# DLRM tower: one-hot numbering moved into the index conversion, one-hots built ahead across blocks, pair moves gathered on one queue, and MLP layer 1 re-interleaved with the Gram batches

A Trainium2 kernel in raw Bass, reviewed for correctness before it was run.

## The reference

~~~python
import numpy as np
import jax
import jax.numpy as jnp
def _softmax(x, axis=-1):
    return jax.nn.softmax(x, axis=axis)
def _gelu(x):
    return jax.nn.gelu(x, approximate=True)
def _silu(x):
    return jax.nn.silu(x)
def _sigmoid(x):
    return jax.nn.sigmoid(x)
def _layernorm(x, axis=-1, eps=1e-05):
    m = jnp.mean(x, axis=axis, keepdims=True)
    v = jnp.var(x, axis=axis, keepdims=True)
    return (x - m) / jnp.sqrt(v + eps)
def _scatter_add(tgt, idx, src, axis=0):
    return tgt.at[idx].add(src)
def _segment_sum(src, seg, n):
    return jax.ops.segment_sum(src, seg, n)
kernel_name = 'mk_dlrm_tower_d1_rec_r8_55c258'
def setup_inputs(seed: int=0):
    np.random.seed(seed)
    _w = jnp.asarray
    def _rec_inputs():
        import jax
        import jax.numpy as jnp
        _tk = jax.random.key(seed)
        ids = jnp.stack([jax.random.randint(jax.random.fold_in(_tk, 200 + f), (2048,), 0, v, jnp.int32) for f, v in enumerate([12500, 1250, 1000, 12500, 1250, 1250, 1000, 125000, 1000, 1000, 12500, 1000, 1250, 1000, 12500, 1000, 1250, 1000, 12500, 1000, 1000, 12500, 12500, 12500, 1250, 1250])], axis=1)
        tbl_0 = 0.05 * jax.random.normal(jax.random.fold_in(_tk, 500 + 0), (12500, 128), jnp.float32)
        tbl_1 = 0.05 * jax.random.normal(jax.random.fold_in(_tk, 500 + 1), (1250, 128), jnp.float32)
        tbl_2 = 0.05 * jax.random.normal(jax.random.fold_in(_tk, 500 + 2), (1000, 128), jnp.float32)
        tbl_3 = 0.05 * jax.random.normal(jax.random.fold_in(_tk, 500 + 3), (12500, 128), jnp.float32)
        tbl_4 = 0.05 * jax.random.normal(jax.random.fold_in(_tk, 500 + 4), (1250, 128), jnp.float32)
        tbl_5 = 0.05 * jax.random.normal(jax.random.fold_in(_tk, 500 + 5), (1250, 128), jnp.float32)
        tbl_6 = 0.05 * jax.random.normal(jax.random.fold_in(_tk, 500 + 6), (1000, 128), jnp.float32)
        tbl_7 = 0.05 * jax.random.normal(jax.random.fold_in(_tk, 500 + 7), (125000, 128), jnp.float32)
        tbl_8 = 0.05 * jax.random.normal(jax.random.fold_in(_tk, 500 + 8), (1000, 128), jnp.float32)
        tbl_9 = 0.05 * jax.random.normal(jax.random.fold_in(_tk, 500 + 9), (1000, 128), jnp.float32)
        tbl_10 = 0.05 * jax.random.normal(jax.random.fold_in(_tk, 500 + 10), (12500, 128), jnp.float32)
        tbl_11 = 0.05 * jax.random.normal(jax.random.fold_in(_tk, 500 + 11), (1000, 128), jnp.float32)
        tbl_12 = 0.05 * jax.random.normal(jax.random.fold_in(_tk, 500 + 12), (1250, 128), jnp.float32)
        tbl_13 = 0.05 * jax.random.normal(jax.random.fold_in(_tk, 500 + 13), (1000, 128), jnp.float32)
        tbl_14 = 0.05 * jax.random.normal(jax.random.fold_in(_tk, 500 + 14), (12500, 128), jnp.float32)
        tbl_15 = 0.05 * jax.random.normal(jax.random.fold_in(_tk, 500 + 15), (1000, 128), jnp.float32)
        tbl_16 = 0.05 * jax.random.normal(jax.random.fold_in(_tk, 500 + 16), (1250, 128), jnp.float32)
        tbl_17 = 0.05 * jax.random.normal(jax.random.fold_in(_tk, 500 + 17), (1000, 128), jnp.float32)
        tbl_18 = 0.05 * jax.random.normal(jax.random.fold_in(_tk, 500 + 18), (12500, 128), jnp.float32)
        tbl_19 = 0.05 * jax.random.normal(jax.random.fold_in(_tk, 500 + 19), (1000, 128), jnp.float32)
        tbl_20 = 0.05 * jax.random.normal(jax.random.fold_in(_tk, 500 + 20), (1000, 128), jnp.float32)
        tbl_21 = 0.05 * jax.random.normal(jax.random.fold_in(_tk, 500 + 21), (12500, 128), jnp.float32)
        tbl_22 = 0.05 * jax.random.normal(jax.random.fold_in(_tk, 500 + 22), (12500, 128), jnp.float32)
        tbl_23 = 0.05 * jax.random.normal(jax.random.fold_in(_tk, 500 + 23), (12500, 128), jnp.float32)
        tbl_24 = 0.05 * jax.random.normal(jax.random.fold_in(_tk, 500 + 24), (1250, 128), jnp.float32)
        tbl_25 = 0.05 * jax.random.normal(jax.random.fold_in(_tk, 500 + 25), (1250, 128), jnp.float32)
        _rk = jax.random.fold_in(_tk, 7)
        r_dense_features = -0.000520686 + 1.00062 * jax.random.normal(jax.random.fold_in(_rk, 101), (2048, 128), jnp.float32)
        W_top1 = 0.0405887 * jax.random.normal(jax.random.fold_in(_tk, 801), (607, 512), jnp.float32)
        W_top2 = 0.0441942 * jax.random.normal(jax.random.fold_in(_tk, 802), (512, 256), jnp.float32)
        W_top3 = 0.0625 * jax.random.normal(jax.random.fold_in(_tk, 803), (256, 1), jnp.float32)
        b_top1 = jnp.zeros((512,), jnp.float32)
        b_top2 = jnp.zeros((256,), jnp.float32)
        return (r_dense_features, ids, tbl_0, tbl_1, tbl_2, tbl_3, tbl_4, tbl_5, tbl_6, tbl_7, tbl_8, tbl_9, tbl_10, tbl_11, tbl_12, tbl_13, tbl_14, tbl_15, tbl_16, tbl_17, tbl_18, tbl_19, tbl_20, tbl_21, tbl_22, tbl_23, tbl_24, tbl_25, W_top1, b_top1, W_top2, b_top2, W_top3)
    r_dense_features, ids, tbl_0, tbl_1, tbl_2, tbl_3, tbl_4, tbl_5, tbl_6, tbl_7, tbl_8, tbl_9, tbl_10, tbl_11, tbl_12, tbl_13, tbl_14, tbl_15, tbl_16, tbl_17, tbl_18, tbl_19, tbl_20, tbl_21, tbl_22, tbl_23, tbl_24, tbl_25, W_top1, b_top1, W_top2, b_top2, W_top3 = _rec_inputs()
    def _L0_rec_setup():
        import jax, jax.numpy as jnp
        import numpy as np
        NUM_SPARSE = 26
        EMBED_DIM = 128
        BATCH = 2048
        key = jax.random.key(seed)
        k1, k2 = jax.random.split(key)
        dense_features = jax.random.normal(k1, (BATCH, EMBED_DIM), dtype=jnp.float32)
        sparse_features = jax.random.normal(k2, (BATCH, NUM_SPARSE, EMBED_DIM), dtype=jnp.float32)
        return {'dense_features': dense_features, 'sparse_features': sparse_features}
    _L0_rec_all = _L0_rec_setup()
    _L0_rec_in = {k: v for k, v in _L0_rec_all.items() if k in ()}
    del _L0_rec_all
    return {'r_dense_features': r_dense_features, 'ids': ids, 'tbl_0': tbl_0, 'tbl_1': tbl_1, 'tbl_2': tbl_2, 'tbl_3': tbl_3, 'tbl_4': tbl_4, 'tbl_5': tbl_5, 'tbl_6': tbl_6, 'tbl_7': tbl_7, 'tbl_8': tbl_8, 'tbl_9': tbl_9, 'tbl_10': tbl_10, 'tbl_11': tbl_11, 'tbl_12': tbl_12, 'tbl_13': tbl_13, 'tbl_14': tbl_14, 'tbl_15': tbl_15, 'tbl_16': tbl_16, 'tbl_17': tbl_17, 'tbl_18': tbl_18, 'tbl_19': tbl_19, 'tbl_20': tbl_20, 'tbl_21': tbl_21, 'tbl_22': tbl_22, 'tbl_23': tbl_23, 'tbl_24': tbl_24, 'tbl_25': tbl_25, 'W_top1': W_top1, 'b_top1': b_top1, 'W_top2': W_top2, 'b_top2': b_top2, 'W_top3': W_top3}
def reference(r_dense_features, ids, tbl_0, tbl_1, tbl_2, tbl_3, tbl_4, tbl_5, tbl_6, tbl_7, tbl_8, tbl_9, tbl_10, tbl_11, tbl_12, tbl_13, tbl_14, tbl_15, tbl_16, tbl_17, tbl_18, tbl_19, tbl_20, tbl_21, tbl_22, tbl_23, tbl_24, tbl_25, W_top1, b_top1, W_top2, b_top2, W_top3):
    import jax
    import jax.numpy as jnp
    def _L0_rec_ref(dense_features, sparse_features):
        import jax, jax.numpy as jnp
        import numpy as np
        NUM_SPARSE = 26
        EMBED_DIM = 128
        BATCH = 2048
        F = NUM_SPARSE + 1
        combined = jnp.concatenate([dense_features[:, None, :], sparse_features], axis=1)
        interactions = jnp.einsum('bfd,bgd->bfg', combined, combined)
        iu, ju = jnp.triu_indices(F, k=1)
        interactions_flat = interactions[:, iu, ju]
        return jnp.concatenate([dense_features, interactions_flat], axis=1)
    e = jnp.stack([tbl_0[ids[:, 0]], tbl_1[ids[:, 1]], tbl_2[ids[:, 2]], tbl_3[ids[:, 3]], tbl_4[ids[:, 4]], tbl_5[ids[:, 5]], tbl_6[ids[:, 6]], tbl_7[ids[:, 7]], tbl_8[ids[:, 8]], tbl_9[ids[:, 9]], tbl_10[ids[:, 10]], tbl_11[ids[:, 11]], tbl_12[ids[:, 12]], tbl_13[ids[:, 13]], tbl_14[ids[:, 14]], tbl_15[ids[:, 15]], tbl_16[ids[:, 16]], tbl_17[ids[:, 17]], tbl_18[ids[:, 18]], tbl_19[ids[:, 19]], tbl_20[ids[:, 20]], tbl_21[ids[:, 21]], tbl_22[ids[:, 22]], tbl_23[ids[:, 23]], tbl_24[ids[:, 24]], tbl_25[ids[:, 25]]], axis=1)
    z = _L0_rec_ref(r_dense_features, e)
    z = z.reshape(z.shape[0], -1)
    h = jnp.concatenate([z, r_dense_features], axis=1)
    h = jnp.maximum(h @ W_top1 + b_top1, 0.0)
    h = jnp.maximum(h @ W_top2 + b_top2, 0.0)
    y = h @ W_top3
    return y
_drawn_inputs = setup_inputs
def setup_inputs(seed=0):
    import zlib
    import numpy as np
    out = dict(_drawn_inputs(seed))
    spreads = {'b_top1': (0.0, 0.1), 'b_top2': (0.0, 0.1)}
    factors = {}
    for name, (base, spread) in spreads.items():
        noise = np.random.default_rng([zlib.crc32(name.encode()), seed]).standard_normal(out[name].shape)
        drawn = base * np.exp(spread * noise) if base else spread * noise
        out[name] = jnp.asarray(drawn.astype(out[name].dtype))
    for name, factor in factors.items():
        out[name] = (out[name] * factor).astype(out[name].dtype)
    return out
~~~

## The kernel before

This version passed the check below.

~~~python
import concourse.bass as bass
from concourse import mybir
from contextlib import ExitStack
F32 = mybir.dt.float32
F32R = mybir.dt.float32r
I32 = mybir.dt.int32
ALU = mybir.AluOpType
ACT = mybir.ActivationFunctionType
P = 128
TABLES = 26
FEATS = TABLES + 1
SELECTED = [2, 6, 8, 9, 11, 13]
GATHERED = [t for t in range(TABLES) if t not in SELECTED]
TILES = 16
BLOCKS = TILES // 2
N = 2 * P
SLOTS = 28
WIDE = 32
ROWS = 1 + len(GATHERED)
QUAD = 4
QUADS = -(-ROWS // QUAD)
SEL = len(SELECTED)
SEL_ROWS = 1000
CHUNK = 125
CHUNKS = SEL_ROWS // CHUNK
PAIRS = SEL // 2
ONE_HOTS = SEL * CHUNKS
RING = 16
GROUP = 4
BATCH = 4
BATCHES = P // (GROUP * BATCH)
COLS = SLOTS // GROUP
HALF = P // GROUP
H1, H2 = 512, 256
K1, K2 = H1 // P, H2 // P
KZ = COLS + 1
def dlrm(nc, x, ids, sel_ids, gathered_tables, selected_tables, w_dense, w_pairs, b1, w2, b2, w3, y):
    x_v = x.rearrange("(p t) d -> p t d", t=TILES)
    ids_v = ids.rearrange("(p t) f -> p t f", t=TILES)
    ctx = ExitStack()
    with ctx:
        def sb(name, shape, dt=F32):
            return ctx.enter_context(nc.sbuf_tensor(name, shape, dt))
        def pb(name, shape):
            return ctx.enter_context(nc.psum_tensor(name, shape, F32))
        def sem(name):
            return ctx.enter_context(nc.semaphore(name))
        idx = [sb(f"idx{i}", [P, TABLES], I32) for i in range(2)]
        rows = [sb(f"rows{i}", [P, ROWS, P]) for i in range(2)]
        et = sb("et", [P, 2, N, WIDE], F32R)
        table_hi = sb("table_hi", [CHUNK, SEL, CHUNKS, P], F32R)
        table_lo = sb("table_lo", [CHUNK, SEL, CHUNKS, P], F32R)
        sel_idx = sb("sel_idx", [CHUNK, SEL, N])
        row_no = sb("row_no", [CHUNK, CHUNKS])
        row_no_int = sb("row_no_int", [CHUNK, CHUNKS], I32)
        one_hot = sb("one_hot", [CHUNK, RING, N], F32R)
        w1 = sb("w1", [P, KZ + 1, H1])
        w2_sb = sb("w2_sb", [P, K1, H2])
        w3_sb = sb("w3_sb", [P, K2])
        b1_sb = sb("b1_sb", [P, K1])
        b2_sb = sb("b2_sb", [P, K2])
        y_sb = sb("y_sb", [P, TILES])
        ident = sb("ident", [P, P])
        work = sb("work", [P, SEL * CHUNKS * P])
        ends = [0]
        for size in (SLOTS * 2 * HALF, GROUP * KZ * 2 * HALF, K1 * N, K2 * N):
            ends.append(ends[-1] + size)
        assert ends[-1] <= SEL * CHUNKS * P
        gram = work[:, ends[0]:ends[1]].rearrange("p (g s) -> p g s", g=SLOTS)
        pairs = work[:, ends[1]:ends[2]].rearrange("p (i c s) -> p i c s", i=GROUP, c=KZ)
        h1 = work[:, ends[2]:ends[3]].rearrange("p (k n) -> p k n", k=K1)
        h2 = work[:, ends[3]:ends[4]].rearrange("p (k t b) -> p k t b", k=K2, t=2)
        ps_t = [pb(f"ps_t{i}", [P, QUAD, P]) for i in range(2)]
        ps_g = [pb(f"ps_g{i}", [P, BATCH, N]) for i in range(2)]
        ps_m = pb("ps_m", [P, K1, N])
        ps_2 = ps_m[:, 0:K2, :]
        ps_y = ps_m[:, K2, 0:2]
        weights_in = sem("weights_in")
        w1_ready = sem("w1_ready")
        ident_ready = sem("ident_ready")
        zeros_ready = sem("zeros_ready")
        row_no_ready = sem("row_no_ready")
        tables_in = [sem(f"tables_in{i}") for i in range(SEL)]
        tables_hi_ready = sem("tables_hi_ready")
        tables_ready = sem("tables_ready")
        idx_in = [sem(f"idx_in{i}") for i in range(2)]
        x_in = [sem(f"x_in{i}") for i in range(2)]
        gathered = [[sem(f"gathered{i}_{q}") for q in range(QUADS)] for i in range(2)]
        sel_idx_in = sem("sel_idx_in")
        sel_idx_ready = sem("sel_idx_ready")
        one_hot_ready = sem("one_hot_ready")
        one_hot_used = sem("one_hot_used")
        sel_hi = sem("sel_hi")
        sel_lo = sem("sel_lo")
        transposed = sem("transposed")
        et_hi = sem("et_hi")
        et_lo = sem("et_lo")
        gram_ready = sem("gram_ready")
        gram_half = sem("gram_half")
        gram_out = sem("gram_out")
        dense_ready = sem("dense_ready")
        pairs_in = [sem(f"pairs_in{i}") for i in range(GROUP)]
        layer1 = sem("layer1")
        h1_ready = sem("h1_ready")
        layer2 = sem("layer2")
        h2_ready = sem("h2_ready")
        layer3 = sem("layer3")
        y_ready = sem("y_ready")
        y_out = sem("y_out")
        def quad(q):
            return range(QUAD * q, min(QUAD * q + QUAD, ROWS))
        def quad_slots(part, par, q):
            return et[:, part, P * par:P * (par + 1), QUAD * q:QUAD * q + len(quad(q))].rearrange("p b f -> p f b")
        def sel_slots(part, k):
            return et[:, part, :, ROWS + 2 * k:ROWS + 2 * k + 2].rearrange("p b f -> p f b")
        def sel_bank(k):
            return ps_t[k % 2][:, :, :].rearrange("p q b -> p (q b)").rearrange("p (f b) -> p f b", f=2)
        def raw_table(i):
            return work[0:CHUNK, CHUNKS * P * i:CHUNKS * P * (i + 1)].rearrange("p (c d) -> p c d", c=CHUNKS)
        def gram_strip(par, m, i):
            s0 = HALF * par + BATCH * m
            return gram[32 * i:32 * i + 32, :, s0:s0 + BATCH].rearrange("p g s -> p s g")
        def diagonal(part, m, i):
            c = SLOTS * (GROUP * part + i)
            return ps_g[m % 2][32 * i:32 * i + 32, :, c:c + SLOTS]
        def move_strip(engine, n, i):
            engine.wait_ge(gram_out, 2 * BATCHES * (n + 1))
            for j in range(GROUP):
                engine.dma_start(pairs[32 * j:32 * j + 32, i, 0:COLS, :],
                                 gram[32 * i:32 * i + 32, COLS * j:COLS * (j + 1), :]).then_inc(pairs_in[i], 16)
        block = ctx.enter_context(nc.Block())
        @block.sync
        def _(sp):
            def load_tile(par, tile):
                sp.dma_start(idx[par][:, :], ids_v[:, bass.ds(tile, 1), :].rearrange("p t f -> p (t f)")).then_inc(idx_in[par], 16)
                sp.dma_start(rows[par][:, 0, :], x_v[:, bass.ds(tile, 1), :].rearrange("p t d -> p (t d)")).then_inc(x_in[par], 16)
            def load_sel_idx(n):
                src = sel_ids[bass.ds(n, 1), :, :].rearrange("n f b -> n (f b)").broadcast_to([CHUNK, SEL * N])
                sp.dma_start(sel_idx[:, :, :].bitcast(I32), src.rearrange("p (f b) -> p f b", f=SEL)).then_inc(sel_idx_in, 16)
            load_tile(0, 0)
            load_sel_idx(0)
            for i in range(SEL):
                sp.dma_start(raw_table(i), selected_tables[i].rearrange("(p c) d -> p c d", p=CHUNK)).then_inc(tables_in[i], 16)
            load_tile(1, 1)
            sp.dma_start(w1[:, 0:COLS, :], w_pairs).then_inc(weights_in, 16)
            sp.dma_start(w1[:, COLS:KZ + 1, :], w_dense).then_inc(weights_in, 16)
            sp.dma_start(w2_sb[:, :, :], w2.rearrange("(k p) n -> p k n", p=P)).then_inc(weights_in, 16)
            sp.dma_start(b1_sb[:, :], b1).then_inc(weights_in, 16)
            sp.dma_start(b2_sb[:, :], b2).then_inc(weights_in, 16)
            sp.dma_start(w3_sb[:, :], w3).then_inc(weights_in, 16)
            with sp.Fori(0, BLOCKS - 1) as n:
                sp.wait_ge(one_hot_ready, ONE_HOTS * (n + 1))
                load_sel_idx(n + 1)
                for par in range(2):
                    sp.wait_ge(transposed, QUADS * (2 * n + par + 1))
                    load_tile(par, 2 * n + 2 + par)
                for i in range(GROUP // 2):
                    move_strip(sp, n, i)
            for i in range(GROUP // 2):
                move_strip(sp, BLOCKS - 1, i)
            sp.wait_ge(y_ready, BLOCKS + 1)
            sp.dma_start(y.rearrange("(p t) o -> p (t o)", t=TILES), y_sb[:, :]).then_inc(y_out, 16)
            sp.wait_ge(y_out, 16)
        @block.gpsimd
        def _(pool):
            pool.memset(ident[:, :], 0.0).then_inc(ident_ready, 1)
            pool.wait_ge(ident_ready, 1)
            pool.affine_select(out=ident[:, :], in_=ident[:, :], compare_op=ALU.not_equal, fill=1.0,
                               base=0, pattern=[[-1, P]], channel_multiplier=1).then_inc(ident_ready, 1)
            pool.iota(row_no_int[:, :], pattern=[[1, CHUNKS]], base=0, channel_multiplier=CHUNKS).then_inc(row_no_ready, 1)
            def gather_tile(par, uses, freed):
                pool.wait_ge(idx_in[par], 16 * uses)
                pool.nop(nofuse=True)
                for q in range(QUADS):
                    if freed is not None:
                        pool.wait_ge(transposed, freed + q + 1)
                        pool.nop(nofuse=True)
                    for f in quad(q):
                        if f:
                            table = GATHERED[f - 1]
                            pool.indirect_dma_start(
                                rows[par][:, f, :], None, gathered_tables[f - 1],
                                bass.IndirectOffsetOnAxis(idx[par][:, table:table + 1], 0)).then_inc(gathered[par][q], 16)
            for par in range(2):
                gather_tile(par, 1, None)
            with pool.Fori(0, BLOCKS - 1) as m:
                for par in range(2):
                    gather_tile(par, m + 2, QUADS * (2 * m + par))
        @block.tensor
        def _(pe):
            def select(n):
                for c in range(ONE_HOTS):
                    k, f = c // (2 * CHUNKS), c // CHUNKS
                    if k >= 2 and c % (2 * CHUNKS) == 0:
                        pe.wait_ge(sel_lo, PAIRS * n + k - 1)
                    pe.wait_ge(one_hot_ready, ONE_HOTS * n + c + 1)
                    out = sel_bank(k)[:, f % 2, :]
                    nc.tensor.matmul(out, table_hi[:, f, c % CHUNKS, :], one_hot[:, c % RING, :],
                                     start=(c % CHUNKS == 0), stop=False)
                    nc.tensor.matmul(out, table_lo[:, f, c % CHUNKS, :], one_hot[:, c % RING, :],
                                     start=False, stop=(c % CHUNKS == CHUNKS - 1)).then_inc(one_hot_used, 1)
            def transpose_quad(n, par, q):
                if q == 0:
                    pe.wait_ge(x_in[par], 16 * (n + 1))
                pe.wait_ge(gathered[par][q], 16 * (len(quad(q)) - (q == 0)) * (n + 1))
                if q >= 2:
                    pe.wait_ge(et_lo, QUADS * (2 * n + par) + q - 1)
                elif par == 0 and q == 0:
                    pe.wait_ge(sel_lo, PAIRS * (n + 1))
                for f in quad(q):
                    last = nc.tensor.transpose(ps_t[q % 2][:, f % QUAD, :], rows[par][:, f, :], ident[:, :])
                last.then_inc(transposed, 1)
            def gram_batch(n, par, m):
                if m == 0:
                    pe.wait_ge(et_lo, QUADS * (2 * n + par + 1))
                if m >= 2 or par:
                    pe.wait_ge(gram_out, BATCHES * (2 * n + par) + m - 1)
                for s in range(BATCH):
                    b = P * par + GROUP * (BATCH * m + s)
                    last = nc.tensor.matmul(
                        ps_g[m % 2][:, s, 0:2 * GROUP * SLOTS].rearrange("p (a b f) -> p a b f", a=2, b=GROUP),
                        et[:, 0, b:b + GROUP, :].rearrange("p b f -> p (b f)"),
                        et[:, :, b:b + GROUP, 0:SLOTS], start=True, stop=True)
                last.then_inc(gram_ready, 1)
            def layer_1(n, start, end):
                for i in range(start, end):
                    h, k = divmod(i, KZ)
                    if i == 0:
                        for strip in range(GROUP):
                            pe.wait_ge(pairs_in[strip], 16 * GROUP * (n + 1))
                        pe.wait_ge(dense_ready, n + 1)
                    if i == K1 // 2 * KZ:
                        pe.wait_ge(y_ready, n + 1)
                    last = nc.tensor.matmul(ps_m[:, h, :], w1[:, k, P * h:P * h + P], pairs[:, :, k, :],
                                            start=(k == 0), stop=(k == KZ - 1))
                    if k == KZ - 1 and h % 2:
                        last.then_inc(layer1, 1)
            def layer_2(n, start, end):
                for i in range(start, end):
                    h, k = divmod(i, K1)
                    if i == 0:
                        pe.wait_ge(h1_ready, K1 * (n + 1))
                    last = nc.tensor.matmul(ps_2[:, h, :], w2_sb[:, k, P * h:P * h + P], h1[:, k, :],
                                            start=(k == 0), stop=(k == K1 - 1))
                if end == K1 * K2:
                    last.then_inc(layer2, 1)
            def layer_3(n):
                pe.wait_ge(h2_ready, K2 * (n + 1))
                for t in range(2):
                    for k in range(K2):
                        last = nc.tensor.matmul(ps_y[:, t:t + 1], h2[:, k, t, :], w3_sb[:, k:k + 1],
                                                start=(k == 0), stop=(k == K2 - 1))
                last.then_inc(layer3, 1)
            def block_step(n, mlp):
                select(n)
                for q in range(QUADS):
                    transpose_quad(n, 0, q)
                    if mlp:
                        layer_1(n - 1, 2 * q, 2 * q + 2)
                done = 2 * QUADS
                for m in range(BATCHES):
                    gram_batch(n, 0, m)
                    if mlp:
                        layer_1(n - 1, done + m, done + m + 1)
                done += BATCHES
                for q in range(QUADS):
                    transpose_quad(n, 1, q)
                    if mlp:
                        layer_1(n - 1, done + 2 * q, K1 * KZ if q == QUADS - 1 else done + 2 * q + 2)
                for m in range(BATCHES):
                    gram_batch(n, 1, m)
                    if mlp and 1 <= m <= 4:
                        layer_2(n - 1, 2 * m - 2, 2 * m)
                if mlp:
                    layer_3(n - 1)
            pe.wait_ge(ident_ready, 2)
            pe.wait_ge(zeros_ready, 1)
            pe.wait_ge(tables_ready, SEL)
            block_step(0, False)
            pe.wait_ge(w1_ready, 1)
            pe.wait_ge(weights_in, 6 * 16)
            with pe.Fori(1, BLOCKS) as n:
                block_step(n, True)
            layer_1(BLOCKS - 1, 0, K1 * KZ)
            layer_2(BLOCKS - 1, 0, K1 * K2)
            layer_3(BLOCKS - 1)
        @block.scalar
        def _(act):
            def float_sel_idx(n):
                act.wait_ge(sel_idx_in, 16 * (n + 1))
                nc.scalar.copy(sel_idx[:, :, :], sel_idx[:, :, :].bitcast(I32)).then_inc(sel_idx_ready, 1)
            def round_selected(n, k):
                act.wait_ge(one_hot_used, ONE_HOTS * n + 2 * CHUNKS * (k + 1))
                nc.scalar.copy(sel_slots(0, k), sel_bank(k)).then_inc(sel_hi, 1)
            def round_tile(n, par):
                for q in range(QUADS):
                    act.wait_ge(transposed, QUADS * (2 * n + par) + q + 1)
                    nc.scalar.copy(quad_slots(0, par, q), ps_t[q % 2][:, 0:len(quad(q)), :]).then_inc(et_hi, 1)
            def halve_gram(n, par, m):
                act.wait_ge(gram_ready, BATCHES * (2 * n + par) + m + 1)
                for i in range(GROUP):
                    nc.scalar.mul(gram_strip(par, m, i), diagonal(0, m, i), 0.5).then_inc(gram_half, 1)
            def relu_1(n, bank):
                act.wait_ge(layer1, K1 // 2 * n + bank + 1)
                for h in (2 * bank, 2 * bank + 1):
                    nc.scalar.activation(h1[:, h, :], ps_m[:, h, :], ACT.Relu, bias=b1_sb[:, h:h + 1]).then_inc(h1_ready, 1)
            def block_step(n, mlp, more):
                for k in range(PAIRS):
                    round_selected(n, k)
                if mlp:
                    act.wait_ge(dense_ready, n)
                round_tile(n, 0)
                for m in range(BATCHES):
                    halve_gram(n, 0, m)
                    if mlp and m == 4:
                        relu_1(n - 1, 0)
                if more:
                    float_sel_idx(n + 1)
                round_tile(n, 1)
                if mlp:
                    relu_1(n - 1, 1)
                for m in range(BATCHES):
                    halve_gram(n, 1, m)
                for i in range(GROUP // 2, GROUP):
                    move_strip(act, n, i)
            float_sel_idx(0)
            for i in range(SEL):
                act.wait_ge(tables_in[i], 16)
                nc.scalar.copy(table_hi[:, i, :, :], raw_table(i)).then_inc(tables_hi_ready, 1)
            block_step(0, False, True)
            act.wait_ge(weights_in, 6 * 16)
            with act.Fori(1, BLOCKS - 1) as n:
                block_step(n, True, True)
            block_step(BLOCKS - 1, True, False)
            relu_1(BLOCKS - 1, 0)
            relu_1(BLOCKS - 1, 1)
        @block.vector
        def _(dve):
            def rest_of_selected(n, k):
                dve.wait_ge(sel_hi, PAIRS * n + k + 1)
                nc.vector.tensor_tensor(sel_slots(1, k), sel_bank(k), sel_slots(0, k).bitcast(F32),
                                        ALU.subtract).then_inc(sel_lo, 1)
            def make_one_hots(n, first):
                dve.wait_ge(sel_idx_ready, n + 1)
                for c in range(ONE_HOTS):
                    if not first or c >= RING:
                        dve.wait_ge(one_hot_used, ONE_HOTS * n + c - RING + 1)
                    nc.vector.tensor_scalar(one_hot[:, c % RING, :], sel_idx[:, c // CHUNKS, :],
                                            row_no[:, c % CHUNKS:c % CHUNKS + 1], None, ALU.is_equal).then_inc(one_hot_ready, 1)
                    k = (c - RING // 2 + 1) // (2 * CHUNKS) - 1
                    if k >= 0 and (c - RING // 2 + 1) % (2 * CHUNKS) == 0:
                        rest_of_selected(n, k)
                rest_of_selected(n, PAIRS - 1)
            def rest_of_tile(n, par):
                for q in range(QUADS):
                    dve.wait_ge(et_hi, QUADS * (2 * n + par) + q + 1)
                    nc.vector.tensor_tensor(quad_slots(1, par, q), ps_t[q % 2][:, 0:len(quad(q)), :],
                                            quad_slots(0, par, q).bitcast(F32), ALU.subtract).then_inc(et_lo, 1)
            def empty_gram(n, par, m):
                for i in range(GROUP):
                    dve.wait_ge(gram_half, GROUP * (BATCHES * (2 * n + par) + m) + i + 1)
                    last = nc.vector.tensor_tensor(gram_strip(par, m, i), diagonal(1, m, i), gram_strip(par, m, i), ALU.add)
                last.then_inc(gram_out, 1)
            def add_dense(n):
                def slot_0(part):
                    return et[:, part, :, 0].rearrange("p (t s i) -> p i t s", t=2, i=GROUP).bitcast(F32)
                nc.vector.tensor_tensor(pairs[:, :, COLS, :].rearrange("p i (t s) -> p i t s", t=2),
                                        slot_0(0), slot_0(1), ALU.add).then_inc(dense_ready, 1)
            def relu_2(n):
                dve.wait_ge(layer2, n + 1)
                for h in range(K2):
                    nc.vector.tensor_scalar(h2[:, h, :, :].rearrange("p t (s i) -> p i t s", i=GROUP),
                                            ps_2[:, h, :].rearrange("p (i t s) -> p i t s", i=GROUP, t=2),
                                            b2_sb[:, h:h + 1], 0.0, ALU.add, ALU.max).then_inc(h2_ready, 1)
            def keep_y(n):
                dve.wait_ge(layer3, n + 1)
                nc.vector.tensor_copy(y_sb[:, bass.ds(2 * n, 2)], ps_y).then_inc(y_ready, 1)
            def block_step(n, mlp):
                make_one_hots(n, not mlp)
                rest_of_tile(n, 0)
                for m in range(BATCHES):
                    empty_gram(n, 0, m)
                rest_of_tile(n, 1)
                for m in range(BATCHES):
                    empty_gram(n, 1, m)
                    if mlp and m == 4:
                        relu_2(n - 1)
                add_dense(n)
                if mlp:
                    keep_y(n - 1)
            nc.vector.memset(et[:, :, :, FEATS:WIDE].rearrange("p a b f -> p (a b) f").bitcast(F32), 0.0).then_inc(zeros_ready, 1)
            nc.vector.memset(y_sb[:, :], 0.0).then_inc(y_ready, 1)
            dve.wait_ge(row_no_ready, 1)
            nc.vector.tensor_copy(row_no[:, :], row_no_int[:, :]).then_inc(row_no_ready, 1)
            for i in range(SEL):
                dve.wait_ge(tables_hi_ready, i + 1)
                nc.vector.tensor_tensor(table_lo[:, i, :, :], raw_table(i), table_hi[:, i, :, :].bitcast(F32),
                                        ALU.subtract).then_inc(tables_ready, 1)
            dve.wait_ge(row_no_ready, 2)
            block_step(0, False)
            dve.wait_ge(weights_in, 6 * 16)
            nc.vector.tensor_tensor(w1[:, COLS, :], w1[:, COLS, :], w1[:, KZ, :], ALU.add).then_inc(w1_ready, 1)
            with dve.Fori(1, BLOCKS) as n:
                block_step(n, True)
            relu_2(BLOCKS - 1)
            keep_y(BLOCKS - 1)
def kernel(**inputs):
    import numpy as np
    import concourse.bacc as bacc
    from concourse.bass_utils import run_bass_kernel_spmd
    nc = bacc.Bacc("TRN2", target_bir_lowering=False, num_devices=1)
    w_top1 = np.asarray(inputs["W_top1"])
    a, b = np.triu_indices(FEATS, k=1)
    slot = np.array([0] + [1 + (GATHERED + SELECTED).index(t) for t in range(TABLES)])
    w_pairs = np.zeros((P, COLS, H1), w_top1.dtype)
    for f, g in ((slot[a], slot[b]), (slot[b], slot[a])):
        w_pairs[32 * (g // COLS) + f, g % COLS] = w_top1[P:P + len(a)]
    ids = np.asarray(inputs["ids"]).reshape(P, BLOCKS, 2, TABLES)
    arrays = {
        "x": inputs["r_dense_features"], "ids": inputs["ids"], "w_pairs": w_pairs,
        "sel_ids": ids[:, :, :, SELECTED].transpose(1, 3, 2, 0).reshape(BLOCKS, SEL, N),
        "w_dense": np.stack([w_top1[0:P], w_top1[P + len(a):]], axis=1),
        "b1": np.asarray(inputs["b_top1"]).reshape(K1, P).T, "w2": inputs["W_top2"],
        "b2": np.asarray(inputs["b_top2"]).reshape(K2, P).T,
        "w3": np.asarray(inputs["W_top3"]).reshape(K2, P).T,
    }
    arrays.update({f"tbl_{i}": inputs[f"tbl_{i}"] for i in range(TABLES)})
    arrays = {k: np.ascontiguousarray(v) for k, v in arrays.items()}
    ap = {k: nc.dram_tensor(k, v.shape, mybir.dt.from_np(v.dtype), kind="ExternalInput").ap() for k, v in arrays.items()}
    y = nc.dram_tensor("y", (TILES * P, 1), F32, kind="ExternalOutput").ap()
    dlrm(nc, ap["x"], ap["ids"], ap["sel_ids"], [ap[f"tbl_{i}"] for i in GATHERED],
         [ap[f"tbl_{i}"] for i in SELECTED], ap["w_dense"], ap["w_pairs"],
         ap["b1"], ap["w2"], ap["b2"], ap["w3"], y)
    return run_bass_kernel_spmd(nc, [arrays], core_ids=[0]).results[0]["y"]
~~~

## The change

The change shortens the critical path between blocks. ScalarE subtracts each partition's first table row while it converts the ids, so that VectorE compares against an immediate chunk number. VectorE builds the first 16 one-hots of the next block between the quads of the current block's second tile, so TensorE can begin selecting at once. All pair-moving DMAs go to the sync queue, which frees ScalarE. Layer 1 of the previous block is spread over the first tile's Gram batches and the second tile's transposes, so that it no longer waits for the pairs early in the block.

~~~diff
--- before.py
+++ after.py
@@ -50,10 +50,10 @@
         et = sb("et", [P, 2, N, WIDE], F32R)
         table_hi = sb("table_hi", [CHUNK, SEL, CHUNKS, P], F32R)
         table_lo = sb("table_lo", [CHUNK, SEL, CHUNKS, P], F32R)
         sel_idx = sb("sel_idx", [CHUNK, SEL, N])
-        row_no = sb("row_no", [CHUNK, CHUNKS])
-        row_no_int = sb("row_no_int", [CHUNK, CHUNKS], I32)
+        first_row = sb("first_row", [CHUNK, 1])
+        first_row_int = sb("first_row_int", [CHUNK, 1], I32)
         one_hot = sb("one_hot", [CHUNK, RING, N], F32R)
         w1 = sb("w1", [P, KZ + 1, H1])
         w2_sb = sb("w2_sb", [P, K1, H2])
         w3_sb = sb("w3_sb", [P, K2])
@@ -78,9 +78,9 @@
         weights_in = sem("weights_in")
         w1_ready = sem("w1_ready")
         ident_ready = sem("ident_ready")
         zeros_ready = sem("zeros_ready")
-        row_no_ready = sem("row_no_ready")
+        first_row_ready = sem("first_row_ready")
         tables_in = [sem(f"tables_in{i}") for i in range(SEL)]
         tables_hi_ready = sem("tables_hi_ready")
         tables_ready = sem("tables_ready")
         idx_in = [sem(f"idx_in{i}") for i in range(2)]
@@ -122,13 +122,8 @@
             return gram[32 * i:32 * i + 32, :, s0:s0 + BATCH].rearrange("p g s -> p s g")
         def diagonal(part, m, i):
             c = SLOTS * (GROUP * part + i)
             return ps_g[m % 2][32 * i:32 * i + 32, :, c:c + SLOTS]
-        def move_strip(engine, n, i):
-            engine.wait_ge(gram_out, 2 * BATCHES * (n + 1))
-            for j in range(GROUP):
-                engine.dma_start(pairs[32 * j:32 * j + 32, i, 0:COLS, :],
-                                 gram[32 * i:32 * i + 32, COLS * j:COLS * (j + 1), :]).then_inc(pairs_in[i], 16)
         block = ctx.enter_context(nc.Block())
         @block.sync
         def _(sp):
             def load_tile(par, tile):
@@ -136,10 +131,16 @@
                 sp.dma_start(rows[par][:, 0, :], x_v[:, bass.ds(tile, 1), :].rearrange("p t d -> p (t d)")).then_inc(x_in[par], 16)
             def load_sel_idx(n):
                 src = sel_ids[bass.ds(n, 1), :, :].rearrange("n f b -> n (f b)").broadcast_to([CHUNK, SEL * N])
                 sp.dma_start(sel_idx[:, :, :].bitcast(I32), src.rearrange("p (f b) -> p f b", f=SEL)).then_inc(sel_idx_in, 16)
+            def move_pairs(n):
+                sp.wait_ge(gram_out, 2 * BATCHES * (n + 1))
+                for i in range(GROUP):
+                    for j in range(GROUP):
+                        sp.dma_start(pairs[32 * j:32 * j + 32, i, 0:COLS, :],
+                                     gram[32 * i:32 * i + 32, COLS * j:COLS * (j + 1), :]).then_inc(pairs_in[i], 16)
+            load_sel_idx(0)
             load_tile(0, 0)
-            load_sel_idx(0)
             for i in range(SEL):
                 sp.dma_start(raw_table(i), selected_tables[i].rearrange("(p c) d -> p c d", p=CHUNK)).then_inc(tables_in[i], 16)
             load_tile(1, 1)
             sp.dma_start(w1[:, 0:COLS, :], w_pairs).then_inc(weights_in, 16)
@@ -153,12 +154,10 @@
                 load_sel_idx(n + 1)
                 for par in range(2):
                     sp.wait_ge(transposed, QUADS * (2 * n + par + 1))
                     load_tile(par, 2 * n + 2 + par)
-                for i in range(GROUP // 2):
-                    move_strip(sp, n, i)
-            for i in range(GROUP // 2):
-                move_strip(sp, BLOCKS - 1, i)
+                move_pairs(n)
+            move_pairs(BLOCKS - 1)
             sp.wait_ge(y_ready, BLOCKS + 1)
             sp.dma_start(y.rearrange("(p t) o -> p (t o)", t=TILES), y_sb[:, :]).then_inc(y_out, 16)
             sp.wait_ge(y_out, 16)
         @block.gpsimd
@@ -166,9 +165,9 @@
             pool.memset(ident[:, :], 0.0).then_inc(ident_ready, 1)
             pool.wait_ge(ident_ready, 1)
             pool.affine_select(out=ident[:, :], in_=ident[:, :], compare_op=ALU.not_equal, fill=1.0,
                                base=0, pattern=[[-1, P]], channel_multiplier=1).then_inc(ident_ready, 1)
-            pool.iota(row_no_int[:, :], pattern=[[1, CHUNKS]], base=0, channel_multiplier=CHUNKS).then_inc(row_no_ready, 1)
+            pool.iota(first_row_int[:, :], pattern=[[1, 1]], base=0, channel_multiplier=-CHUNKS).then_inc(first_row_ready, 1)
             def gather_tile(par, uses, freed):
                 pool.wait_ge(idx_in[par], 16 * uses)
                 pool.nop(nofuse=True)
                 for q in range(QUADS):
@@ -254,20 +253,17 @@
             def block_step(n, mlp):
                 select(n)
                 for q in range(QUADS):
                     transpose_quad(n, 0, q)
-                    if mlp:
-                        layer_1(n - 1, 2 * q, 2 * q + 2)
-                done = 2 * QUADS
+                half = K1 * KZ // 2
                 for m in range(BATCHES):
                     gram_batch(n, 0, m)
                     if mlp:
-                        layer_1(n - 1, done + m, done + m + 1)
-                done += BATCHES
+                        layer_1(n - 1, half * m // BATCHES, half * (m + 1) // BATCHES)
                 for q in range(QUADS):
                     transpose_quad(n, 1, q)
                     if mlp:
-                        layer_1(n - 1, done + 2 * q, K1 * KZ if q == QUADS - 1 else done + 2 * q + 2)
+                        layer_1(n - 1, half + half * q // QUADS, half + half * (q + 1) // QUADS)
                 for m in range(BATCHES):
                     gram_batch(n, 1, m)
                     if mlp and 1 <= m <= 4:
                         layer_2(n - 1, 2 * m - 2, 2 * m)
@@ -285,11 +281,12 @@
             layer_2(BLOCKS - 1, 0, K1 * K2)
             layer_3(BLOCKS - 1)
         @block.scalar
         def _(act):
-            def float_sel_idx(n):
+            def shift_sel_idx(n):
                 act.wait_ge(sel_idx_in, 16 * (n + 1))
-                nc.scalar.copy(sel_idx[:, :, :], sel_idx[:, :, :].bitcast(I32)).then_inc(sel_idx_ready, 1)
+                nc.scalar.activation(sel_idx[:, :, :], sel_idx[:, :, :].bitcast(I32), ACT.Identity,
+                                     bias=first_row[:, 0:1]).then_inc(sel_idx_ready, 1)
             def round_selected(n, k):
                 act.wait_ge(one_hot_used, ONE_HOTS * n + 2 * CHUNKS * (k + 1))
                 nc.scalar.copy(sel_slots(0, k), sel_bank(k)).then_inc(sel_hi, 1)
             def round_tile(n, par):
@@ -311,20 +308,19 @@
                     act.wait_ge(dense_ready, n)
                 round_tile(n, 0)
                 for m in range(BATCHES):
                     halve_gram(n, 0, m)
-                    if mlp and m == 4:
-                        relu_1(n - 1, 0)
+                if mlp:
+                    relu_1(n - 1, 0)
                 if more:
-                    float_sel_idx(n + 1)
+                    shift_sel_idx(n + 1)
                 round_tile(n, 1)
                 if mlp:
                     relu_1(n - 1, 1)
                 for m in range(BATCHES):
                     halve_gram(n, 1, m)
-                for i in range(GROUP // 2, GROUP):
-                    move_strip(act, n, i)
-            float_sel_idx(0)
+            act.wait_ge(first_row_ready, 2)
+            shift_sel_idx(0)
             for i in range(SEL):
                 act.wait_ge(tables_in[i], 16)
                 nc.scalar.copy(table_hi[:, i, :, :], raw_table(i)).then_inc(tables_hi_ready, 1)
             block_step(0, False, True)
@@ -339,24 +335,23 @@
             def rest_of_selected(n, k):
                 dve.wait_ge(sel_hi, PAIRS * n + k + 1)
                 nc.vector.tensor_tensor(sel_slots(1, k), sel_bank(k), sel_slots(0, k).bitcast(F32),
                                         ALU.subtract).then_inc(sel_lo, 1)
-            def make_one_hots(n, first):
-                dve.wait_ge(sel_idx_ready, n + 1)
-                for c in range(ONE_HOTS):
-                    if not first or c >= RING:
+            def make_one_hots(n, start, end, first=False):
+                if start == 0:
+                    dve.wait_ge(sel_idx_ready, n + 1)
+                for c in range(start, end):
+                    if not first:
                         dve.wait_ge(one_hot_used, ONE_HOTS * n + c - RING + 1)
                     nc.vector.tensor_scalar(one_hot[:, c % RING, :], sel_idx[:, c // CHUNKS, :],
-                                            row_no[:, c % CHUNKS:c % CHUNKS + 1], None, ALU.is_equal).then_inc(one_hot_ready, 1)
+                                            float(c % CHUNKS), None, ALU.is_equal).then_inc(one_hot_ready, 1)
                     k = (c - RING // 2 + 1) // (2 * CHUNKS) - 1
                     if k >= 0 and (c - RING // 2 + 1) % (2 * CHUNKS) == 0:
                         rest_of_selected(n, k)
-                rest_of_selected(n, PAIRS - 1)
-            def rest_of_tile(n, par):
-                for q in range(QUADS):
-                    dve.wait_ge(et_hi, QUADS * (2 * n + par) + q + 1)
-                    nc.vector.tensor_tensor(quad_slots(1, par, q), ps_t[q % 2][:, 0:len(quad(q)), :],
-                                            quad_slots(0, par, q).bitcast(F32), ALU.subtract).then_inc(et_lo, 1)
+            def rest_of_quad(n, par, q):
+                dve.wait_ge(et_hi, QUADS * (2 * n + par) + q + 1)
+                nc.vector.tensor_tensor(quad_slots(1, par, q), ps_t[q % 2][:, 0:len(quad(q)), :],
+                                        quad_slots(0, par, q).bitcast(F32), ALU.subtract).then_inc(et_lo, 1)
             def empty_gram(n, par, m):
                 for i in range(GROUP):
                     dve.wait_ge(gram_half, GROUP * (BATCHES * (2 * n + par) + m) + i + 1)
                     last = nc.vector.tensor_tensor(gram_strip(par, m, i), diagonal(1, m, i), gram_strip(par, m, i), ALU.add)
@@ -374,14 +369,19 @@
                                             b2_sb[:, h:h + 1], 0.0, ALU.add, ALU.max).then_inc(h2_ready, 1)
             def keep_y(n):
                 dve.wait_ge(layer3, n + 1)
                 nc.vector.tensor_copy(y_sb[:, bass.ds(2 * n, 2)], ps_y).then_inc(y_ready, 1)
-            def block_step(n, mlp):
-                make_one_hots(n, not mlp)
-                rest_of_tile(n, 0)
+            def block_step(n, mlp, more):
+                make_one_hots(n, RING, ONE_HOTS)
+                rest_of_selected(n, PAIRS - 1)
+                for q in range(QUADS):
+                    rest_of_quad(n, 0, q)
                 for m in range(BATCHES):
                     empty_gram(n, 0, m)
-                rest_of_tile(n, 1)
+                for q in range(QUADS):
+                    rest_of_quad(n, 1, q)
+                    if more:
+                        make_one_hots(n + 1, RING * q // QUADS, RING * (q + 1) // QUADS)
                 for m in range(BATCHES):
                     empty_gram(n, 1, m)
                     if mlp and m == 4:
                         relu_2(n - 1)
@@ -389,20 +389,21 @@
                 if mlp:
                     keep_y(n - 1)
             nc.vector.memset(et[:, :, :, FEATS:WIDE].rearrange("p a b f -> p (a b) f").bitcast(F32), 0.0).then_inc(zeros_ready, 1)
             nc.vector.memset(y_sb[:, :], 0.0).then_inc(y_ready, 1)
-            dve.wait_ge(row_no_ready, 1)
-            nc.vector.tensor_copy(row_no[:, :], row_no_int[:, :]).then_inc(row_no_ready, 1)
+            dve.wait_ge(first_row_ready, 1)
+            nc.vector.tensor_copy(first_row[:, :], first_row_int[:, :]).then_inc(first_row_ready, 1)
             for i in range(SEL):
                 dve.wait_ge(tables_hi_ready, i + 1)
                 nc.vector.tensor_tensor(table_lo[:, i, :, :], raw_table(i), table_hi[:, i, :, :].bitcast(F32),
                                         ALU.subtract).then_inc(tables_ready, 1)
-            dve.wait_ge(row_no_ready, 2)
-            block_step(0, False)
+            make_one_hots(0, 0, RING, True)
+            block_step(0, False, True)
             dve.wait_ge(weights_in, 6 * 16)
             nc.vector.tensor_tensor(w1[:, COLS, :], w1[:, COLS, :], w1[:, KZ, :], ALU.add).then_inc(w1_ready, 1)
-            with dve.Fori(1, BLOCKS) as n:
-                block_step(n, True)
+            with dve.Fori(1, BLOCKS - 1) as n:
+                block_step(n, True, True)
+            block_step(BLOCKS - 1, True, False)
             relu_2(BLOCKS - 1)
             keep_y(BLOCKS - 1)
 def kernel(**inputs):
     import numpy as np
~~~

## The check

The check is the build for the chip, then a run in the instruction-level simulator with its race detector on. The run must end, and the outputs must be finite and agree with the reference within bounds. The ways it can end:

A. it passes
B. a data race: two accesses to the same memory (SBUF, PSUM or DRAM) that nothing orders, a PSUM bank conflict among them
C. a semaphore race: a wait that different increments can meet, or an increment or clear that is not ordered with a wait and can change what the wait sees
D. deadlock or hang: instructions wait on each other for ever, whether the build finds the cycle, the simulator stops, or the run times out
E. NaN or inf turns up in an output or on the way
F. wrong values: finite, but they differ from the reference by more than the check allows
G. a read of memory that was never written or still holds another tile's data, or an access out of bounds
H. the build refuses the kernel: no space, an operand or instruction that the hardware rules do not allow, or a check of the builder such as low-precision accumulation
I. the chip stops the program with an error

## The review, before the run

**`gram` reuse against the pair-moving DMAs (least trusted).** `move_pairs(n)` reads all of `gram` by DMA, and completion is signalled only on `pairs_in[i]`. The one wait on `pairs_in` is in `layer_1`, under `if i == 0`.

- Before: `layer_1(n - 1, 2 * q, 2 * q + 2)` ran with q=0 straight after the first transpose quad of block n. TensorE had therefore seen `pairs_in` before `gram_batch(n, 0, 0)`. Through `gram_ready`, ScalarE's first overwrite of `gram` came after the DMA reads.
- After: the first call is `layer_1(n - 1, half * m // BATCHES, ...)` with m=0, placed after `gram_batch(n, 0, m)`. Batch 0 of block n carries no wait on `pairs_in`. It waits only on `et_lo`, because `if m >= 2 or par` is false.

Take n=1. ScalarE's `halve_gram(1, 0, 0)` waits for `gram_ready >= 17`, which `gram_batch(1, 0, 0)` supplies. It then writes `gram[32*i:32*i+32, :, 0:4]` for each strip, and VectorE's `empty_gram(1, 0, 0)` writes the same bytes. The 16 DMAs of `move_pairs(0)` read those columns and started on `gram_out >= 16`.

Other possible orderings:
- `dense_ready` comes from VectorE after `empty_gram`, not from the DMAs.
- `x_in`, `idx_in` and `sel_idx_in` for block 1 belong to loads issued before `move_pairs(0)`.
- Issue order on SP is not a substitute for a wait on completion; the Trainium skill's page "DMA: Bandwidth & Descriptors" gives the completion semaphore as the ordering a kernel author has.

Nothing orders the DMA read before the write. Batches 1 to 7 are safe because they follow the `pairs_in` waits. In time, `select(n)` with 96 matmuls probably hides the transfer, so values may be right, but a happens-before detector should report it.

**`pairs`.** `move_pairs(n)` follows `gram_out >= 16(n+1)`. That needs `gram_batch(n, 1, 7)`, which comes after the last `layer_1(n-1)` matmul. Safe.

**`pairs_in` counts.** Four DMAs of 16 per strip per block, 64(n+1) in total, match `16 * GROUP * (n + 1)`. The next set starts only after the previous wait has passed.

**One-hot ring.** 48 is a multiple of 16. For block n+1, slot c was last index 48n+32+c, and the wait is `one_hot_used >= 48n+33+c`. Right. For c<16, k is negative, so no `rest_of_selected` is called early. The final one moved into `block_step`.

**`sel_idx`.** The reload waits for `one_hot_ready >= 48(n+1)`, after the last comparison of block n. ScalarE shifts only after `sel_idx_in`, and VectorE waits for `sel_idx_ready >= n+2`. Safe.

**`first_row`.** Iota raises the semaphore to 1 and the VectorE copy to 2; ScalarE waits for 2. The copy precedes every VectorE wait on tables, so there is no cycle.

**Numerics.** The value is id − 8p, compared with c in 0..7. This matches the row layout `(p c)` and is exact in fp32.

**`ps_m`.** h=0,1 share one bank and h=2,3 the other. Layer 1 splits 32 steps as 16 and 16, in steps of 2 over eight batches, then 0,2,5,8,10,13,16 over six quads. `relu_1(n-1, 0)` reads bank 0 while TensorE writes bank 1. `y_ready` guards i=16, and `dense_ready` follows `relu_2` on VectorE. Safe.

**Deadlock.** `shift_sel_idx(n+1)` precedes `round_tile(n, 1)`, and VectorE needs it only after quad 0 of tile 1. `relu_1(n-1, 0)` needs Gram batches whose `gram_out` waits VectorE satisfies, and `pairs_in` and `dense_ready` of block n-1, which need nothing of block n. SP's load precedes its `move_pairs(n)`. No cycle found.

**Build.** PSUM stays at 8 banks. An Identity activation with a `[125, 1]` bias and an immediate scalar are ordinary forms.

Chances: A 9%, B 84%, C 2%, D 2%, E 0%, F 1%, G 1%, H 1%, I 0%.
Forecast: B.

## The result

The version failed with a data race.

~~~text
RaceCondition: Single-core race (core 0)
WRITE(work) without proper synchronization with prior op READ(work) that updates pairs_in0 to 16, but this WRITE only waited on pairs_in0 >= 0. The prior op is SDMA packets on HWDGE queue of SP (qSPDynamicHW) engines 0,1,2,3,4,5,6,7,8,9,10,11,12,13,14,15 (#22 on engine 0).
Prior Instruction I-121 :  SP DMACopy wait:S[gram_out]>=R[SP_tmp_118] out=[dt.float32@work_set+1792:[[6144, 32], [1, 448]]] in=[dt.float32@work_set:[[6144, 32], [1, 448]]] queue=qSPDynamicHW mode=Copy oob_is_err=True cce_op=AluOpType.bypass single_packet=False ant_dge_precooked=False  update:S[pairs_in0]+=16
Current Instruction I-1537 : ACT Activation wait:S[gram_ready]>=R[Activation_tmp_1534] out=[dt.float32@work_set:[[6144, 32], [1, 4], [64, 28]]] in=[dt.float32@ps_g0_set:[[1024, 32], [256, 4], [1, 28]], 0, 0.5, 0] func=ActivationFunctionType.Identity  update:S[gram_half]++1
~~~

## The repair

A later version passed the same check. Against the failing version:

~~~diff
--- before.py
+++ after.py
@@ -307,6 +307,9 @@
                 if mlp:
                     act.wait_ge(dense_ready, n)
                 round_tile(n, 0)
+                if mlp:
+                    for i in range(GROUP):
+                        act.wait_ge(pairs_in[i], 16 * GROUP * n)
                 for m in range(BATCHES):
                     halve_gram(n, 0, m)
                 if mlp:
~~~

## Why

**The fault.** `gram` is a single buffer that every block refills. `move_pairs(n)` copies it into `pairs` by DMA, and the end of those reads is signalled only by `.then_inc(pairs_in[i], 16)`. In the failing version the only engine that waits on `pairs_in` is TensorE, in `layer_1` under `if i == 0`.

The passing version called `layer_1(n - 1, 2 * q, 2 * q + 2)` after each transpose quad of the first tile. At q=0 TensorE met the `pairs_in` waits, so its later increments of `transposed` and `gram_ready` carried that order to ScalarE. The change moved the first call to `layer_1(n - 1, half * m // BATCHES, half * (m + 1) // BATCHES)`, placed after `gram_batch(n, 0, m)`. At m=0 the batch raises `gram_ready` before TensorE has looked at `pairs_in`.

**The message.** `gram` takes the first 28 × 64 = 1792 elements of `work`, so `work_set+1792` is the start of `pairs`. The DMA reads partitions 0-31 from element 0, 7 × 64 = 448 elements, and brings `pairs_in0` to 16. It is strip 0, j=0 of `move_pairs(0)`, the first increment of that semaphore.

The Activation writes 32 partitions from element 0, 4 samples by 28 slots at step 64, scaled by 0.5, and raises `gram_half`. That is `gram_strip(0, 0, 0)`, written by `halve_gram(n, 0, 0)`. It is block 1's:
- Block 0's write comes before `gram_out` reaches 16, which the DMA waits for.
- By block 2 ScalarE would hold `pairs_in0 >= 64` by way of TensorE.

In block 1, ScalarE's wait is `gram_ready >= 17`. The chain behind it holds nothing from `pairs_in`, so the tool says the write "only waited on pairs_in0 >= 0". Both are on partitions 0-31, and the first seven of the Activation's 28 four-element runs lie inside the DMA's 448 elements.

**The repair.** Its three lines make ScalarE wait for `pairs_in[i]` to reach `16 * GROUP * n` on all four strips before `halve_gram(n, 0, 0)`. Block n-1 brings each strip's semaphore to 4 × 16 × n, so that value means every DMA read of the earlier block has completed. There is one wait for each strip, since strip i's writes overlap only the DMAs that raise `pairs_in[i]`.

VectorE's write in `empty_gram` is covered too, since it waits on `gram_half`. The next set of moves needs `gram_out` from block n, which comes after this wait, so no later increment can meet it early. This is a real ordering, so it cures the fault, and the version with it passed.

**Not the cause.** Putting all pair moves on SP did not open the gap: strips 0 and 1 were already issued from SP in the passing version. The `first_row` shift, the early one-hots and the later `relu_1` are still in the repaired version. No line of the repair is unrelated.

**Not settled.** The result shown is one race report. It does not show whether the failing version's values would have been wrong, nor whether the detector would also have named the other strips.

## On a chip

It could do harm: if a DMA of `move_pairs(n)` is still reading when ScalarE writes `gram_strip(0, 0, i)`, `pairs` can receive half products of the next block and layer 1 can give wrong sums without an error. The Trainium skill's page "DMA: Bandwidth & Descriptors" gives the completion semaphore as the ordering an author has, and ScalarE lacked it here. The code puts most of block n+1's selection and its first-tile transposes between the two, so the reads may well finish in time; nothing shown measures that.

## The review in hindsight

The review was right in letter and place. The deciding step was to note that the first `layer_1` call now stands after `gram_batch(n, 0, m)`, so "Batch 0 of block n carries no wait on `pairs_in`". It worked this out for n=1 with `gram_ready >= 17` and named `halve_gram(1, 0, 0)` and the 16 DMAs of `move_pairs(0)`, which contain the pair that the tool later reported. It also rightly limited the gap to batch 0.

The old order did reach ScalarE through `gram_ready`, as the review says; `transposed` carried it as well, from quad 1 on. One small gap did not change the outcome. In its list of other orderings it left out `gathered`, which TensorE also waits on. That path is closed by `gather_tile`, which waits only on `idx_in` and `transposed`; neither implies that the pair DMAs have completed.

## What to carry to other kernels

When a step that contains a semaphore wait is moved later on one engine, list every engine that relied on that wait at second hand, and check that each buffer's next writer still comes after it. An engine that overwrites a DMA's source buffer must be ordered after that DMA's completion, as must an engine that uses the copied data. Give the overwriting engine its own wait, with the count worked out for every trip, so that the order does not rest on where another engine's wait stands.
